# A change to a kernel

A Trainium2 kernel in raw Bass. Each change is traced through the code before it is run; then its result is given, and at the end why.

## The inputs

From the reference program:

~~~python
kernel_name = 'mk_flamingo_gated_d1_seqx_r4_21e41c'
~~~

The reference program's inputs, by name, type and shape:

~~~text
x: float32 [8, 256, 512]
ctx_2048: float32 [8, 256, 512]
g_xattn: float32 [1]
g_ffn: float32 [1]
L0_ffn_norm_w: float32 [512]
L0_ffn_gate_w: float32 [16, 512]
L0_ffn_gate_b: float32 [16]
L0_ffn_w1: float32 [16, 1024, 512]
L0_ffn_b1: float32 [16, 1024]
L0_ffn_w2: float32 [16, 512, 512]
L0_ffn_b2: float32 [16, 512]
~~~

## The kernel

This version passes the check below.

~~~python
from contextlib import ExitStack
import numpy as np
import concourse.bass as bass
from concourse import mybir
ALU = mybir.AluOpType
AF = mybir.ActivationFunctionType
F32 = mybir.dt.float32
F32R = mybir.dt.float32r
BF16 = mybir.dt.bfloat16
I32 = mybir.dt.int32
U32 = mybir.dt.uint32
AX = mybir.AxisListType.X
B = 8
S = 256
H = 512
E = 16
K = 4
M = B * S
NI = M // 128
NT = M * K // 128 + E - 1
ENDS = (72, 75)
VT = E * NI
NTP = 80
ROW = H + E
WS = 4 * 1536
NCH = 4
CW = 1536
POOL_HOTS = ()
EPS = 1e-5
LIMIT = 7.0
ALPHA = 1.702
C_ID = 0
C_SU = 128
C_IOTA = 256
C_TOK = 512
C_SEL = 528
C_CNT = 579
C_STEP = 611
C_PAD = 612
C_N = 613
def shape_constants():
    c = np.zeros((128, C_N), np.float32)
    p = np.arange(128)
    c[:, C_ID:C_ID + 128] = np.eye(128)
    c[:, C_SU:C_SU + 128] = p[:, None] < p[None, :]
    c[:, C_IOTA:C_IOTA + 256] = np.arange(256)
    c[:, C_TOK:C_TOK + NI] = 128 * np.arange(NI) + p[:, None] + 1
    sel = np.zeros((128, 3, E + 1), np.float32)
    for h in range(2):
        sel[p, h, 8 * h + p // 16] = 1
        sel[:, h, E] = p % 16
    for q in range(128):
        if q < E - 1:
            sel[q, 2, q + 1] = 1
        else:
            sel[q, 2, E] = 1000
    c[:, C_SEL:C_SEL + 51] = sel.reshape(128, 51)
    q = p[:E - 1]
    cnt = np.zeros((128, 2, E), np.float32)
    cnt[q, 0, q] = 1
    cnt[q, 1, q + 1] = 1
    cnt[q, 1, q] = -1
    c[:, C_CNT:C_CNT + 32] = cnt.reshape(128, 32)
    c[:E - 1, C_STEP] = (q + 1) % 3 - q % 3
    c[:, C_PAD] = M + 1 + p
    return c
class Line:
    def __init__(self, name, sem):
        self.name, self.sem, self.n, self.items, self.seen = name, sem, 0, [], {}
    def put(self, fn, *waits, on=None):
        if on is not None:
            on[1] += 1
            self._push(fn, waits, (on[0], 1))
            return (on[0], on[1])
        self.n += 1
        self._push(fn, waits, (self.sem, 1))
        return (self.sem, self.n)
    def dma(self, fn, chan, *waits):
        chan[1] += 16
        self._push(fn, waits, (chan[0], 16))
        return (chan[0], chan[1])
    def only(self, cond):
        self.items.append((cond, None, "if"))
    def close(self):
        self.items.append((None, None, "end"))
    def run(self, fn, *waits):
        self._push(fn, waits, None)
    def _push(self, fn, waits, inc):
        need = []
        for sem, val in waits:
            if self.seen.get(sem.name, 0) < val:
                self.seen[sem.name] = val
                need.append((sem, val))
        self.items.append((fn, need, inc))
    def emit(self, eng):
        inside = []
        for fn, need, inc in self.items:
            if inc == "if":
                inside.append(ExitStack())
                inside[-1].enter_context(eng.If(fn(eng)))
            elif inc == "end":
                inside.pop().close()
            else:
                for sem, val in need:
                    eng.wait_ge(sem, val)
                ins = fn(eng)
                if inc is not None:
                    ins.then_inc(*inc)
def build(nc, x, ctx, ctxT, gx, gf, nw, gw, gb, wts, bias, cst, out):
    with ExitStack() as es:
        rows = nc.dram_tensor("rows", (M, ROW), F32, kind="Internal").ap()
        top = [16512]
        def at(name, shape, dt, offset):
            return nc.alloc_sbuf_tensor_at(name, shape, dt, offset=offset)
        def sb(name, shape, dt=F32):
            n = int(np.prod(shape[1:])) * mybir.dt.size(dt)
            t = at(name, shape, dt, top[0])
            top[0] += (n + 31) // 32 * 32
            return t
        HI = top[0]
        RAW = HI + 12 * WS
        BIAS = RAW + 12 * WS
        REST = BIAS + 12 * CW
        Wh = at("Wh", [128, 3, WS], F32R, HI)
        Wf = at("Wf", [128, 3, WS], F32, RAW)
        Wl = at("Wl", [128, 3, WS], F32R, RAW)
        Bs = at("Bs", [128, 3, CW], F32, BIAS)
        top[0] = REST
        C = sb("C", [128, C_N])
        te = sb("te", [128, 5, NTP], I32)
        src = sb("src", [128, NTP], I32)
        dst = sb("dst", [128, NTP], I32)
        Ei = sb("Ei", [128, E], I32)
        gcol = [sb(f"gcol{i}", [128, 1]) for i in range(4)]
        ones = sb("ones", [128, 128], BF16)
        stepb = sb("stepb", [128, 128], BF16)
        cntb = sb("cntb", [128, 2, 128], BF16)
        Ni = sb("Ni", [128, E], I32)
        Ti = sb("Ti", [128, E], I32)
        Tf = sb("Tf", [128, E])
        Ee = sb("Ee", [128, E])
        Tx = sb("Tx", [128, E + 1])
        us = sb("us", [128, 3, E + 1])
        uu = sb("uu", [128, 3])
        ut = sb("ut", [128, 2, E])
        un = sb("un", [128, 2])
        Sm = sb("Sm", [128, 2, NTP])
        cm = sb("cm", [128, NTP], BF16)
        tab = sb("tab", [128, VT])
        tabT = sb("tabT", [128, 2, 128])
        iv = sb("iv", [128, NTP])
        j4 = sb("j4", [128, NTP])
        fl = [sb(f"fl{i}", [128, NTP]) for i in range(NCH)]
        Tm = sb("Tm", [128, 1])
        tail = top[0]
        xg = [sb(f"xg{i}", [128, ROW]) for i in range(4)]
        xTh = [sb(f"xTh{i}", [128, 4, 128], F32R) for i in range(2)]
        xTl = [sb(f"xTl{i}", [128, 4, 128], F32R) for i in range(2)]
        av_ = sb("av_", [128, H])
        sg = sb("sg", [128, H])
        bv_ = sb("bv_", [128, H])
        hh = sb("hh", [128, H])
        aTh = sb("aTh", [128, 4, 128], F32R)
        aTl = sb("aTl", [128, 4, 128], F32R)
        ys = [sb(f"ys{i}", [128, H]) for i in range(3)]
        small = top[0]
        top[0] = RAW + 4 * WS
        Sc = [sb(f"Sc{i}", [128, 4, H]) for i in range(2)]
        Qt = [sb(f"Qt{i}", [128, 2, H]) for i in range(2)]
        assert top[0] <= RAW + 8 * WS
        Kt = [sb(f"Kt{i}", [128, 2, H]) for i in range(2)]
        Vt = [sb(f"Vt{i}", [128, 4, S]) for i in range(2)]
        OV = sb("OV", [128, 2 * K, VT], F32R)
        assert top[0] <= BIAS
        top[0] = BIAS + 8 * CW
        OL = sb("OL", [128, 2 * K, 128], F32R)
        assert top[0] <= REST
        top[0] = HI + 4 * WS
        X = [sb(f"X{i}", [128, 2, H]) for i in range(3)]
        x1 = [sb(f"x1_{i}", [128, 2, H]) for i in range(2)]
        tt = [sb(f"tt{i}", [128, 2, ROW]) for i in range(2)]
        base = [sb(f"base{i}", [128, 2, H]) for i in range(2)]
        tTs = [sb(f"tTs{i}", [128, 4, 128]) for i in range(2)]
        nwb = sb("nwb", [128, H])
        zero = sb("zero", [128, H])
        assert top[0] <= RAW
        top[0] = tail
        gwT = sb("gwT", [128, 4, E])
        gbb = sb("gbb", [128, E])
        gg = sb("gg", [128, 2])
        tg = sb("tg", [128, 2])
        tn = sb("tn", [128, 2])
        mh = sb("mh", [128, 4])
        SUb = sb("SUb", [128, 128], BF16)
        Mac = sb("Mac", [128, B + 1, E], BF16)
        st = sb("st", [128, 2, 6])
        mv = [sb(f"mv{i}", [128, 2, 2]) for i in range(2)]
        ve = [sb(f"ve{i}", [128, 2]) for i in range(2)]
        rs = [sb(f"rs{i}", [128, 2]) for i in range(2)]
        nb = [sb(f"nb{i}", [128, 2]) for i in range(2)]
        st1 = sb("st1", [128, 2, 6])
        mv1 = [sb(f"mv1_{i}", [128, 2, 2]) for i in range(2)]
        ve1 = [sb(f"ve1_{i}", [128, 2, 2]) for i in range(2)]
        rs1 = [sb(f"rs1_{i}", [128, 2, 2]) for i in range(2)]
        c1 = [sb(f"c1_{i}", [128, 2]) for i in range(2)]
        mc = [sb(f"mc_{i}", [128, 2]) for i in range(2)]
        nt = [sb(f"nt_{i}", [128, 2]) for i in range(2)]
        Lg = sb("Lg", [128, 2, E])
        mx = sb("mx", [128, 2, 8])
        ix = sb("ix", [128, 2, 8], U32)
        dd = sb("dd", [128, 2, K])
        s1 = sb("s1", [128, 2, K])
        s2 = sb("s2", [128, 2, K])
        ex = sb("ex", [128, 2, K])
        zz = sb("zz", [128, 2])
        gk = sb("gk", [128, 2, K])
        idf = [sb(f"idf{i}", [128, 2, K]) for i in range(2)]
        oh = [sb(f"oh{i}", [128, 2, K, E]) for i in range(2)]
        og = sb("og", [128, 2, K, E])
        op = sb("op", [128, 2, K, E])
        mk = [sb(f"mk{i}", [128, 2, E], BF16) for i in range(2)]
        ms = sb("ms", [128, E], BF16)
        rr = sb("rr", [128, 2 * K])
        rh = sb("rh", [128, 2 * K], I32)
        vt = sb("vt", [128, 2 * K])
        lof = sb("lof", [128, 2 * K])
        assert max(top[0], small) <= 229368, (top[0], small)
        ps = [es.enter_context(nc.psum_tensor(f"ps{i}", [128, 512], F32)) for i in range(8)]
        sem = lambda n: es.enter_context(nc.semaphore(n))
        chans = []
        def chan(n):
            chans.append([sem(n), 0])
            return chans[-1]
        s_raw = chan("s_raw")
        s_hi = chan("s_hi")
        s_lo = chan("s_lo")
        s_yb = chan("s_yb")
        PE, ACT, DVE, POOL, SP = [Line(n, sem(n)) for n in ("pe", "act", "dve", "pool", "sp")]
        d_c = chan("d_c")
        d_c2 = chan("d_c2")
        d_x = [chan(f"d_x{i}") for i in range(3)]
        d_k = [chan(f"d_k{i}") for i in range(2)]
        d_v = [chan(f"d_v{i}") for i in range(2)]
        d_o = [chan(f"d_o{i}") for i in range(2)]
        d_r = [chan(f"d_r{i}") for i in range(2)]
        d_z = chan("d_z")
        d_w = [chan(f"d_w{i}") for i in range(3)]
        d_g = [chan(f"d_g{i}") for i in range(4)]
        d_s = chan("d_s")
        xb = x.rearrange("(b j p) h -> b p j h", j=2, p=128)
        cb = ctx.rearrange("b (j p) h -> b p j h", p=128)
        ob = out[0:M, :].rearrange("(b j p) h -> b p j h", j=2, p=128)
        rb = rows.rearrange("(b j p) h -> b p j h", j=2, p=128)
        idm = C[:, C_ID:C_ID + 128]
        iota = lambda n: C[:, C_IOTA:C_IOTA + n]
        T = {}
        was = lambda *key: [T[key]] if key in T else []
        def load_x(b):
            T["lx", b] = SP.dma(lambda e: e.dma_start(X[b % 3][:], xb[b]), d_x[b % 3], *was("x1", b - 3))
        def load_k(b):
            T["lk", b] = SP.dma(lambda e: e.dma_start(Kt[b % 2][:], cb[b]), d_k[b % 2], *was("qk", b - 2))
        def load_v(b):
            T["lv", b] = SP.dma(lambda e: e.dma_start(Vt[b % 2][:], ctxT[b]), d_v[b % 2], *was("av", b - 2))
        def ln(b):
            i = b % 2
            for j in range(2):
                t = DVE.put(lambda e, j=j: e.bn_stats(st[:, j, :], X[b % 3][:, j, :]), T["lx", b])
                yield
            for j in range(2):
                t = DVE.put(lambda e, j=j: e.bn_aggr(mv[i][:, j, :], st[:, j, :]), t, *was("nq", b - 2))
                yield
            t = DVE.put(lambda e: e.tensor_scalar(ve[i][:], mv[i][:, :, 1], EPS, None, op0=ALU.add), t)
            p = POOL.put(lambda e: e.tensor_tensor(rs[i][:], ve[i][:], mh[:, 0:2], ALU.pow), t)
            yield
            T["nb", b] = DVE.put(lambda e: e.scalar_tensor_tensor(nb[i][:], mv[i][:, :, 0], -1.0, rs[i][:], ALU.mult, ALU.mult), p)
            yield
        def norm_q(b):
            i = b % 2
            for j in range(2):
                T["q", b] = T["nq", b] = ACT.put(lambda e, j=j: e.activation(
                    Qt[i][:, j, :], X[b % 3][:, j, :], AF.Identity, bias=nb[i][:, j:j + 1], scale=rs[i][:, j:j + 1]),
                    T["nb", b], *was("qk", b - 2))
        def qk(b, cs):
            i = b % 2
            for c in cs:
                def mm(e, c=c):
                    for k in range(2):
                        m = e.matmul(ps[c % 2][:], Qt[i][:, k, 128 * c:128 * c + 128], Kt[i][:, k, :], start=(k == 0), stop=(k == 1))
                    return m
                T["qk", b] = PE.put(mm, T["q", b], T["lk", b], *was("sg", c % 2))
                T["sg", c % 2] = T["sc", b] = ACT.put(
                    lambda e, c=c: e.activation(Sc[i][:, c, :], ps[c % 2][:], AF.Sigmoid, scale=1.0 / 16.0), T["qk", b], *was("av", b - 2))
        def av(b):
            i = b % 2
            for j in range(2):
                def mm(e, j=j):
                    for c in range(4):
                        m = e.matmul(ps[2 + j][:], Vt[i][:, c, 128 * j:128 * j + 128], Sc[i][:, c, :], start=(c == 0), stop=(c == 3))
                    return m
                T["av", b] = T["avj", j] = PE.put(mm, T["sc", b], T["lv", b], *was("x1j", j))
        def add_x(b):
            for j in range(2):
                T["x1j", j] = T["x1", b] = DVE.put(
                    lambda e, j=j: e.scalar_tensor_tensor(x1[b % 2][:, j, :], ps[2 + j][:], tg[:, 0:1], X[b % 3][:, j, :], ALU.mult, ALU.add),
                    T["avj", j], T["tg"], *was("base", b - 2), *was("tn", b - 2))
        def ffn_in(b):
            i = b % 2
            for j in range(2):
                t = DVE.put(lambda e, j=j: e.bn_stats(st1[:, j, :], x1[b % 2][:, j, :]), T["x1", b])
                yield
            for j in range(2):
                t = DVE.put(lambda e, j=j: e.bn_aggr(mv1[i][:, j, :], st1[:, j, :]), t, *was("base", b - 2))
                yield
            t0 = DVE.put(lambda e: e.tensor_scalar(ve1[i][:, 0, :], mv1[i][:, :, 1], EPS, None, op0=ALU.add), t)
            yield
            t = DVE.put(lambda e: e.scalar_tensor_tensor(ve1[i][:, 1, :], ve1[i][:, 0, :], EPS, mv1[i][:, :, 1], ALU.mult, ALU.add), t0)
            p = POOL.put(lambda e: e.tensor_tensor(rs1[i][:].rearrange("p a j -> p (a j)"), ve1[i][:].rearrange("p a j -> p (a j)"), mh[:], ALU.pow), t)
            yield
            T["nt", b] = DVE.put(lambda e: e.scalar_tensor_tensor(nt[i][:], mv1[i][:, :, 0], -1.0, rs1[i][:, 1, :], ALU.mult, ALU.mult), p)
            yield
            DVE.put(lambda e: e.tensor_scalar(c1[i][:], rs1[i][:, 0, :], tg[:, 1:2], 1.0, op0=ALU.mult, op1=ALU.add), p)
            yield
            T["mc", b] = DVE.put(lambda e: e.scalar_tensor_tensor(mc[i][:], rs1[i][:, 0, :], tn[:, 1:2], mv1[i][:, :, 0], ALU.mult, ALU.mult), p)
            yield
        def norm_t(b):
            i = b % 2
            for j in range(2):
                T["tn", b] = ACT.put(lambda e, j=j: e.activation(tt[i][:, j, 0:H], x1[b % 2][:, j, :], AF.Identity, bias=nt[i][:, j:j + 1],
                                                                 scale=rs1[i][:, 1, j:j + 1]), T["nt", b], *was("st_row", b - 2))
            for j in range(2):
                T["t", b] = POOL.put(lambda e, j=j: e.tensor_tensor(tt[i][:, j, 0:H], tt[i][:, j, 0:H], nwb[:], ALU.mult), T["tn", b])
            for j in range(2):
                T["base", b] = POOL.put(lambda e, j=j: e.tensor_scalar(base[i][:, j, :], x1[b % 2][:, j, :], c1[i][:, j:j + 1],
                                                                      mc[i][:, j:j + 1], op0=ALU.mult, op1=ALU.add),
                                        T["mc", b], *was("st_base", b - 2))
            T["st_base", b] = SP.dma(lambda e: e.dma_start(ob[b], base[i][:]), d_o[i], T["base", b])
        def logits(b):
            i = b % 2
            for j in range(2):
                def tr(e, j=j):
                    for c in range(4):
                        m = e.transpose(ps[4 + j][:, 128 * c:128 * c + 128], tt[i][:, j, 128 * c:128 * c + 128], idm)
                    return m
                t = PE.put(tr, T["t", b], *was("tTc", j))
                T["tTc", j] = ACT.put(lambda e, j=j: e.copy(tTs[j][:], ps[4 + j][:].rearrange("p (c t) -> p c t", c=4)), t, *was("lgm", j))
            for j in range(2):
                def mm(e, j=j):
                    for c in range(4):
                        m = e.matmul(ps[6][:, 16 * j:16 * j + 16], tTs[j][:, c, :], gwT[:, c, :], start=(c == 0), stop=(c == 3))
                    return m
                T["lgm", j] = T["lg", b] = PE.put(mm, T["tTc", j], *was("lgr"))
        def choose(b):
            i = b % 2
            t = T[("lgr",)] = DVE.put(lambda e: e.tensor_tensor(Lg[:], ps[6][:, 0:32].rearrange("p (j e) -> p j e", j=2),
                                                               gbb[:].unsqueeze(1).broadcast_to((128, 2, E)), ALU.add), T["lg", b])
            yield
            for j in range(2):
                t2 = DVE.put(lambda e, j=j: e.max(mx[:, j, :], Lg[:, j, :]), t)
                yield
            td = DVE.put(lambda e: e.tensor_tensor(dd[:], mx[:, :, 0:K], mx[:, :, 0:1].broadcast_to((128, 2, K)), ALU.subtract), t2)
            ACT.put(lambda e: e.activation(s1[:], dd[:], AF.Sigmoid), td)
            ts = ACT.put(lambda e: e.activation(s2[:], dd[:], AF.Sigmoid, scale=-1.0), td)
            yield
            for j in range(2):
                t2 = DVE.put(lambda e, j=j: e.max_index(ix[:, j, :], mx[:, j, :], Lg[:, j, :]), t2)
                yield
            t = DVE.put(lambda e: e.tensor_copy(idf[i][:], ix[:, :, 0:K]), t2)
            yield
            to = DVE.put(lambda e: e.tensor_tensor(
                oh[i][:].rearrange("p j k e -> p (j k) e"), idf[i][:].rearrange("p j k -> p (j k)").unsqueeze(2).broadcast_to((128, 2 * K, E)),
                iota(E).unsqueeze(1).broadcast_to((128, 2 * K, E)), ALU.is_equal), t)
            yield
            def red(e):
                with nc.allow_low_precision(reason="counts up to 4"):
                    return e.tensor_reduce(mk[i][:], oh[i][:].rearrange("p j k e -> p j e k"), AX, ALU.add)
            t = T["mk", b] = DVE.put(red, to, *was("pm", b - 2))
            p = POOL.put(lambda e: e.tensor_tensor(ms[:], mk[i][:, 0, :], mk[i][:, 1, :], ALU.add), t)
            T["mac", b + 1] = POOL.put(lambda e: e.tensor_tensor(Mac[:, b + 1, :], Mac[:, b, :], ms[:], ALU.add), p)
            yield
            t = DVE.put(lambda e: e.reciprocal(s2[:], s2[:]), ts)
            yield
            t = DVE.put(lambda e: e.tensor_tensor(ex[:], s1[:], s2[:], ALU.mult), t)
            yield
            t = DVE.put(lambda e: e.tensor_reduce(zz[:], ex[:], AX, ALU.add), t)
            yield
            t = DVE.put(lambda e: e.reciprocal(zz[:], zz[:]), t)
            yield
            t = DVE.put(lambda e: e.scalar_tensor_tensor(gk[:], ex[:], tg[:, 1:2], zz[:].unsqueeze(2).broadcast_to((128, 2, K)),
                                                         ALU.mult, ALU.mult), t)
            yield
            t = DVE.put(lambda e: e.tensor_tensor(
                og[:].rearrange("p j k e -> p (j k) e"), oh[i][:].rearrange("p j k e -> p (j k) e"),
                gk[:].rearrange("p j k -> p (j k)").unsqueeze(2).broadcast_to((128, 2 * K, E)), ALU.mult), t)
            yield
            t = DVE.put(lambda e: e.tensor_reduce(tt[i][:, :, H:ROW], og[:].rearrange("p j k e -> p j e k"), AX, ALU.add), t,
                        *was("st_row", b - 2))
            T["st_row", b] = SP.dma(lambda e: e.dma_start(rb[b], tt[i][:]), d_r[i], t, T["t", b])
            yield
        def before(b):
            i = b % 2
            def mm(e):
                e.matmul(ps[6][:, 32:48], SUb[:], mk[i][:, 0, :], start=True, stop=False)
                e.matmul(ps[6][:, 32:48], ones[:], Mac[:, b, :], start=False, stop=True)
                e.matmul(ps[6][:, 48:64], SUb[:], mk[i][:, 1, :], start=True, stop=False)
                e.matmul(ps[6][:, 48:64], ones[:], Mac[:, b, :], start=False, stop=False)
                return e.matmul(ps[6][:, 48:64], ones[:], mk[i][:, 0, :], start=False, stop=True)
            T["pm", b] = PE.put(mm, T["mk", b], T["mac", b], T["consts"], *was("prr"))
        def rank(b):
            i = b % 2
            t = T[("prr",)] = DVE.put(lambda e: e.tensor_tensor(
                op[:], oh[i][:], ps[6][:, 32:64].rearrange("p (j e) -> p j e", j=2).unsqueeze(2).broadcast_to((128, 2, K, E)), ALU.mult),
                T["pm", b])
            yield
            tr = DVE.put(lambda e: e.tensor_reduce(rr[:], op[:].rearrange("p j k e -> p (j k) e"), AX, ALU.add), t)
            yield
            th = DVE.put(lambda e: e.tensor_scalar(rh[:], rr[:], 1.0 / 128, -127.0 / 256, op0=ALU.mult, op1=ALU.add), tr)
            yield
            T["vt", b] = DVE.put(lambda e: e.scalar_tensor_tensor(vt[:], idf[i][:].rearrange("p j k -> p (j k)"), float(NI), rh[:],
                                                                  ALU.mult, ALU.add), th, *was("ov", b - 1))
            yield
            T["lo", b] = DVE.put(lambda e: e.scalar_tensor_tensor(lof[:], rh[:], -128.0, rr[:], ALU.mult, ALU.add), th)
            yield
        def one_hots(b):
            for q in range(2 * K):
                T["ol", b] = DVE.put(lambda e, q=q: e.tensor_scalar(OL[:, q, :], iota(128), lof[:, q:q + 1], None, op0=ALU.is_equal),
                                     T["lo", b], *was("tb", b - 1))
                yield
                n = 2 * b + q // K
                eng = POOL if q in POOL_HOTS else DVE
                T["ov" + eng.name, b] = eng.put(lambda e, q=q, n=n: e.tensor_scalar(
                    OV[:, q, :], iota(VT), vt[:, q:q + 1], C[:, C_TOK + n:C_TOK + n + 1], op0=ALU.is_equal, op1=ALU.mult),
                    T["vt", b], *was("tb", b - 1))
                yield
            T["ov", b] = T["ovpool", b] if POOL_HOTS else T["ovdve", b]
        def table(b):
            def mm(e):
                for q in range(2 * K):
                    m = e.matmul(ps[7][:, 0:VT], OL[:, q, :], OV[:, q, :], start=(b == 0 and q == 0), stop=(b == B - 1 and q == 2 * K - 1))
                return m
            T["tb", b] = PE.put(mm, T["ol", b], T["ovdve", b], T["ov", b])
        def load_w(e_, *w):
            s_ = e_ % 3
            SP.dma(lambda e: e.dma_start(Wf[:, s_, :], wts[e_]), d_w[s_], *w)
            SP.dma(lambda e: e.dma_start(Bs[:, s_, :], bias[e_:e_ + 1, :].partition_broadcast(128)), d_w[s_])
        def landed(e_):
            SP.run(lambda e: e.wait_ge(d_w[e_ % 3][0], 32 * (e_ // 3 + 1)))
            SP.run(lambda e: e.sem_inc(s_raw[0], 1))
        SP.dma(lambda e: e.dma_start(C[:], cst), d_c)
        SP.dma(lambda e: e.dma_start(gg[:, 0:1], gx.partition_broadcast(128)), d_c)
        T["ld"] = SP.dma(lambda e: e.dma_start(gg[:, 1:2], gf.partition_broadcast(128)), d_c)
        load_x(0)
        load_k(0)
        load_v(0)
        SP.dma(lambda e: e.dma_start(nwb[:], nw.partition_broadcast(128)), d_c2)
        SP.dma(lambda e: e.dma_start(gwT[:], gw), d_c2)
        T["ld2"] = SP.dma(lambda e: e.dma_start(gbb[:], gb.partition_broadcast(128)), d_c2)
        load_x(1)
        load_k(1)
        load_v(1)
        load_x(2)
        t = ACT.put(lambda e: e.activation(tg[:], gg[:], AF.Tanh), T["ld"])
        T["tg"] = ACT.put(lambda e: e.activation(tn[:], gg[:], AF.Tanh, scale=-1.0), T["ld"])
        T["mh"] = POOL.put(lambda e: e.memset(mh[:], -0.5))
        DVE.put(lambda e: e.memset(ones[:], 1.0))
        DVE.put(lambda e: e.memset(Mac[:, 0, :], 0.0))
        DVE.put(lambda e: e.memset(Tx[:, E:E + 1], 1.0))
        t = DVE.put(lambda e: e.memset(zero[:], 0.0))
        T["zero"] = SP.dma(lambda e: e.dma_start(out[M:M + 128, :], zero[:]), d_z, t)
        DVE.put(lambda e: e.tensor_copy(SUb[:], C[:, C_SU:C_SU + 128]), T["ld"])
        T["consts"] = T["mac", 0] = DVE.put(lambda e: e.tensor_copy(stepb[:], C[:, C_STEP:C_STEP + 1].broadcast_to((128, 128))), T["ld"])
        def weave(*gens):
            gens = list(gens)
            while gens:
                for g in list(gens):
                    if next(g, gens) is gens:
                        gens.remove(g)
        POOL.run(lambda e: None, T["mh"])
        weave(ln(0))
        norm_q(0)
        DVE.run(lambda e: None, T["ld2"], T["tg"])
        PE.run(lambda e: None, T["ld"], T["ld2"])
        POOL.run(lambda e: None, T["ld2"])
        on = lambda f, b: [f(b)] if 0 <= b < B else []
        for s_ in range(B + 3):
            if s_ < B:
                qk(s_, (0, 1))
            if 0 <= s_ - 2 < B:
                norm_t(s_ - 2)
            if s_ < B:
                qk(s_, (2, 3))
            if 2 <= s_ + 2 < B:
                load_k(s_ + 2)
            if s_ >= 3:
                before(s_ - 3)
                weave(rank(s_ - 3))
                weave(one_hots(s_ - 3))
            if s_ + 1 < B:
                weave(ln(s_ + 1))
                norm_q(s_ + 1)
            if 0 <= s_ - 1 < B:
                av(s_ - 1)
                add_x(s_ - 1)
            if s_ >= 3:
                table(s_ - 3)
            if 0 <= s_ - 2 < B:
                logits(s_ - 2)
            if 1 <= s_ and s_ + 2 < B:
                load_x(s_ + 2)
            if 1 <= s_ and s_ + 1 < B:
                load_v(s_ + 1)
            if s_ == 3:
                load_w(0)
                landed(0)
            weave(*on(ffn_in, s_ - 1), *on(choose, s_ - 2))
        for c in range(NCH):
            w = slice(c * CW, c * CW + CW)
            t = ACT.put(lambda e, w=w: e.copy(Wh[:, 0, w], Wf[:, 0, w]), (s_raw[0], 1), on=s_hi)
            T["lo0"] = POOL.put(lambda e, w=w: e.tensor_tensor(Wl[:, 0, w], Wf[:, 0, w], Wh[:, 0, w].bitcast(F32), ALU.subtract), t, on=s_lo)
        t = PE.put(lambda e: e.matmul(ps[6][:, 64:64 + E], ones[:], Mac[:, B, :], start=True, stop=True), T["mac", B])
        t = DVE.put(lambda e: e.tensor_scalar(Ni[:], ps[6][:, 64:64 + E], 127.0, None, op0=ALU.add), t)
        t = DVE.put(lambda e: e.tensor_scalar(Ti[:], Ni[:], 7, None, op0=ALU.arith_shift_right), t)
        t = DVE.put(lambda e: e.tensor_scalar(Tf[:], Ti[:], 1.0, None, op0=ALU.max), t)
        tf = t
        t = DVE.put(lambda e: e.tensor_tensor_scan(Ee[:], Tf[:], Tf[:], 0.0, ALU.add, ALU.bypass), t)
        te_ = t
        t = DVE.put(lambda e: e.tensor_tensor(Tx[:, 0:E], Ee[:], Tf[:], ALU.subtract), t)
        t = DVE.put(lambda e: e.tensor_tensor(us[:], C[:, C_SEL:C_SEL + 51].rearrange("p (c e) -> p c e", c=3),
                                             Tx[:].unsqueeze(1).broadcast_to((128, 3, E + 1)), ALU.mult), t)
        t = DVE.put(lambda e: e.tensor_reduce(uu[:], us[:], AX, ALU.add), t)
        for c in range(2):
            ts = DVE.put(lambda e, c=c: e.tensor_scalar(Sm[:, c, :], iota(NTP), uu[:, c:c + 1], None, op0=ALU.is_equal), t)
        tc = DVE.put(lambda e: e.tensor_scalar(cm[:], iota(NTP), uu[:, 2:3], None, op0=ALU.is_ge), t)
        p = ACT.put(lambda e: e.copy(tab[:], ps[7][:, 0:VT]), T["tb", B - 1])
        def mm(e):
            for c in range(2):
                m = e.transpose(ps[4][:, 128 * c:128 * c + 128], tab[:, 128 * c:128 * c + 128], idm)
            return m
        p = PE.put(mm, p, T["tTc", 0])
        p = ACT.put(lambda e: e.copy(tabT[:], ps[4][:, 0:256].rearrange("p (c t) -> p c t", c=2)), p)
        def mm(e):
            for c in range(2):
                m = e.matmul(ps[6][:, 0:NTP], tabT[:, c, :], Sm[:, c, :], start=(c == 0), stop=(c == 1))
            return m
        p = PE.put(mm, p, ts, tf, T[("prr",)], T[("lgr",)])
        T["src"] = DVE.put(lambda e: e.tensor_scalar(src[:], ps[6][:, 0:NTP], -1.0, 0.0, op0=ALU.add, op1=ALU.max), p)
        t = DVE.put(lambda e: e.tensor_scalar(iv[:], ps[6][:, 0:NTP], 0.0, C[:, C_PAD:C_PAD + 1], op0=ALU.is_equal, op1=ALU.mult), p)
        T["dst"] = DVE.put(lambda e: e.scalar_tensor_tensor(dst[:], ps[6][:, 0:NTP], -1.0, iv[:], ALU.add, ALU.add), t)
        def mm(e):
            e.matmul(ps[5][:, 0:NTP], ones[:], cm[:], start=True, stop=True)
            return e.matmul(ps[5][:, NTP:2 * NTP], stepb[:], cm[:], start=True, stop=True)
        p = PE.put(mm, tc, T["tTc", 1])
        DVE.put(lambda e: e.tensor_copy(te[:, 0:2, :], ps[5][:, 0:2 * NTP].rearrange("p (a t) -> p a t", a=2)), p)
        T["tabs"] = DVE.put(lambda e: e.tensor_scalar(te[:, 2, :], ps[5][:, 0:NTP], 4.0, 4.0, op0=ALU.mult, op1=ALU.add), p)
        T["ends"] = DVE.put(lambda e: e.tensor_copy(Ei[:], Ee[:]), te_)
        t = DVE.put(lambda e: e.tensor_tensor(ut[:], C[:, C_CNT:C_CNT + 32].rearrange("p (c e) -> p c e", c=2),
                                             Tf[:].unsqueeze(1).broadcast_to((128, 2, E)), ALU.mult), tf)
        t = DVE.put(lambda e: e.tensor_reduce(un[:], ut[:], AX, ALU.add), t)
        t = DVE.put(lambda e: e.tensor_copy(cntb[:], un[:].unsqueeze(2).broadcast_to((128, 2, 128))), t)
        def mm(e):
            e.matmul(ps[5][:, 160:160 + NTP], cntb[:, 0, :], cm[:], start=True, stop=True)
            return e.matmul(ps[5][:, 240:240 + NTP], cntb[:, 1, :], cm[:], start=True, stop=True)
        p = PE.put(mm, t)
        t = DVE.put(lambda e: e.tensor_tensor(j4[:], iota(NTP), ps[5][:, 160:160 + NTP], ALU.subtract), p)
        tn_ = DVE.put(lambda e: e.tensor_scalar(Tm[:], Tf[:, 0:1], -1.0, None, op0=ALU.add))
        tn_ = DVE.put(lambda e: e.tensor_scalar(iv[:], ps[5][:, 240:240 + NTP], Tm[:, 0:1], 1.0, op0=ALU.add, op1=ALU.max), p, T["dst"], tn_)
        t = DVE.put(lambda e: e.tensor_scalar(j4[:], j4[:], 4.0, None, op0=ALU.mult), t)
        for m_ in range(NCH):
            t = DVE.put(lambda e, m_=m_: e.scalar_tensor_tensor(fl[m_][:], iv[:], float(m_ + 1), j4[:], ALU.mult, ALU.is_le), t, tn_)
        for m_ in range(1, NCH):
            t = DVE.put(lambda e, m_=m_: e.tensor_tensor(fl[0][:], fl[0][:], fl[m_][:], ALU.add), t)
        t = DVE.put(lambda e: e.tensor_tensor(fl[0][:], fl[0][:], te[:, 2, :], ALU.add), t, T["tabs"])
        T["cp"] = DVE.put(lambda e: e.tensor_scalar(te[:, 3, :], fl[0][:], float(NCH * E), None, op0=ALU.min), t)
        load_w(1, T["av", B - 1])
        load_w(2, T["av", B - 1], T["tb", B - 1])
        def refill(e_):
            def w(e):
                v = e.value_load(Ei[0:1, e_ - 3:e_ - 2], min_val=1, max_val=NT)
                e.wait_ge(s_yb[0], v)
            SP.run(w, T["ends"])
            load_w(e_)
        landed(1)
        landed(2)
        for e_ in range(3, E):
            refill(e_)
            landed(e_)
        def gather(t):
            w = was("tx", t - 4) + was("gc", t - 4) + ([T["src"], T["st_row", B - 1], T["st_row", B - 2]] if t < 4 else [])
            T["ga", t] = POOL.dma(lambda e: e.indirect_dma_start(
                xg[t % 4][:], None, rows, bass.IndirectOffsetOnAxis(src[:, t:t + 1], axis=0)), d_g[t % 4], *w)
        def scatter(t):
            w = was("sca", t - 1) if t else [T["dst"], T["st_base", B - 1], T["st_base", B - 2], T["zero"]]
            T["sca", t] = POOL.dma(lambda e: e.indirect_dma_start(
                out, bass.IndirectOffsetOnAxis(dst[:, t:t + 1], axis=0), ys[t % 3][:], None, compute_op=ALU.add), d_s, T["ys", t], *w)
        R = {}
        def slot(e, t, load=False):
            if load:
                R[e, t] = e.value_load(te[0:1, 1, t:t + 1], min_val=0, max_val=2)
            return R[e, t]
        PX, PA, PB_, PT, PY = ps[0], ps[1], ps[2], ps[3], ps[4]
        PASSES = ((0, 0), (1, 0), (0, 1))
        def chunks(e, t):
            g0 = e.value_load(te[0:1, 3, t:t + 1], min_val=NCH, max_val=NCH * E)
            g1 = e.value_load(te[0:1, 3, t + 1:t + 2], min_val=NCH, max_val=NCH * E)
            return g0, g1
        def place(g):
            return slice(None), bass.ds((g >> 2) % 3, 1), bass.ds((g % NCH) * CW, CW)
        ACT.run(lambda e: None, T["st_base", B - 1], T["st_row", B - 1], T["st_base", B - 2], T["st_row", B - 2], T["zero"])
        def make_hi(t):
            def f(e):
                g0, g1 = chunks(e, t)
                with e.If(g0 < g1):
                    with e.Fori(g0, g1) as g:
                        e.wait_ge(s_raw[0], e.snap((g >> 2) + 1))
                        w = place(g)
                        e.copy(Wh[w], Wf[w]).then_inc(s_hi[0], 1)
            ACT.run(f, T["cp"])
        def make_lo(t):
            def f(e):
                g0, g1 = chunks(e, t)
                with e.If(g0 < g1):
                    with e.Fori(g0, g1) as g:
                        e.wait_ge(s_hi[0], e.snap(g + 1))
                        w = place(g)
                        e.tensor_tensor(Wl[w], Wf[w], Wh[w].bitcast(F32), ALU.subtract).then_inc(s_lo[0], 1)
            POOL.run(f, T["cp"])
        def trans_x(t):
            i = t % 2
            def tr(e):
                for c in range(4):
                    m = e.transpose(PX[:, 128 * c:128 * c + 128], xg[t % 4][:, 128 * c:128 * c + 128], idm)
                return m
            T["tx", t] = PE.put(tr, T["ga", t], *(was("xTl", t - 1) if t else [T["sc", B - 1]]))
            px = PX[:].rearrange("p (c t) -> p c t", c=4)
            k = ACT.put(lambda e: e.copy(xTh[i][:], px), T["tx", t], *was("l1b", t - 2))
            T["xTl", t] = DVE.put(lambda e: e.tensor_tensor(xTl[i][:], px, xTh[i][:].bitcast(F32), ALU.subtract), k)
        def gate(t):
            def gc(e):
                r = e.value_load(te[0:1, 0, t:t + 1], min_val=0, max_val=E - 1)
                return e.copy(gcol[t % 4][:], xg[t % 4][:, H:ROW][:, bass.ds(r, 1)])
            T["gc", t] = ACT.put(gc, T["ga", t], T["tabs"], *was("ys", t - 4))
        def product(e, P_, lh, r, col):
            n = 0
            for c in range(4):
                for xl, wl in PASSES:
                    at_ = CW * c + col
                    m = e.matmul(P_[:], lh[xl][:, c, :], (Wh, Wl)[wl][:, bass.ds(r, 1), at_:at_ + H], start=(n == 0), stop=(n == 11))
                    n += 1
            return m
        def l1(t, half):
            P_ = (PA, PB_)[half]
            def mm(e):
                if half == 0:
                    made = e.value_load(te[0:1, 2, t:t + 1], min_val=NCH, max_val=NCH * E)
                    slot(e, t, True)
                    e.wait_ge(s_lo[0], made)
                return product(e, P_, (xTh[t % 2], xTl[t % 2]), slot(e, t), H * half)
            T["l1" + "ab"[half], t] = PE.put(mm, T["xTl", t], T["tabs"], *was("h" + "ab"[half], t - 1))
        def act_a(t):
            def f(e):
                r = slot(e, t, True)
                return e.tensor_tensor(av_[:], PA[:], Bs[:, bass.ds(r, 1), 0:H], ALU.add)
            k = T["ha", t] = DVE.put(f, T["l1a", t], T["tabs"], *was("h", t - 1), *was("sg", t - 1))
            k = DVE.put(lambda e: e.tensor_scalar(av_[:], av_[:], LIMIT, None, op0=ALU.min), k)
            T["a", t] = k
        def sigm(t):
            T["sg", t] = ACT.put(lambda e: e.activation(sg[:], av_[:], AF.Sigmoid, scale=ALPHA), T["a", t], *was("h", t - 1))
        def act_b(t):
            k = T["hb", t] = DVE.put(lambda e: e.tensor_tensor(bv_[:], PB_[:], Bs[:, bass.ds(slot(e, t), 1), H:2 * H], ALU.add),
                                     T["l1b", t])
            k = DVE.put(lambda e: e.tensor_scalar(bv_[:], bv_[:], LIMIT, -LIMIT, op0=ALU.min, op1=ALU.max), k)
            k = DVE.put(lambda e: e.scalar_tensor_tensor(bv_[:], bv_[:], 1.0, av_[:], ALU.add, ALU.mult), k)
            T["h", t] = DVE.put(lambda e: e.tensor_tensor(hh[:], bv_[:], sg[:], ALU.mult), k, T["sg", t], *was("ta", t - 1))
        def trans_a(t):
            def tr(e):
                for c in range(4):
                    m = e.transpose(PT[:, 128 * c:128 * c + 128], hh[:, 128 * c:128 * c + 128], idm)
                return m
            T["ta", t] = PE.put(tr, T["h", t], *was("aTl", t - 1))
            pt = PT[:].rearrange("p (c t) -> p c t", c=4)
            k = ACT.put(lambda e: e.copy(aTh[:], pt), T["ta", t], *was("l2", t - 1))
            T["aTl", t] = DVE.put(lambda e: e.tensor_tensor(aTl[:], pt, aTh[:].bitcast(F32), ALU.subtract), k)
        def l2(t):
            T["l2", t] = PE.put(lambda e: product(e, PY, (aTh, aTl), slot(e, t, t + 1 in ENDS), 2 * H), T["aTl", t], *was("yb", t - 1))
        def out_y(t):
            y = ys[t % 3]
            T["yb", t] = DVE.put(lambda e: e.tensor_tensor(y[:], PY[:], Bs[:, bass.ds(slot(e, t, t + 1 in ENDS), 1), 2 * H:CW], ALU.add),
                                 T["l2", t], *was("sca", t - 3), on=s_yb)
            T["ys", t] = ACT.put(lambda e: e.activation(y[:], y[:], AF.Copy, scale=gcol[t % 4][:]), T["yb", t], T["gc", t])
        gather(0)
        gather(1)
        gather(2)
        trans_x(0)
        gate(0)
        def start(t):
            l1(t, 0)
            act_a(t)
            if t >= 1:
                trans_a(t - 1)
            if t + 3 < NT:
                gather(t + 3)
            if t + 1 < NT:
                trans_x(t + 1)
                gate(t + 1)
            sigm(t)
            make_hi(t)
            make_lo(t)
            l1(t, 1)
            act_b(t)
            if t >= 1:
                l2(t - 1)
                out_y(t - 1)
                scatter(t - 1)
        def finish(t):
            trans_a(t - 1)
            l2(t - 1)
            out_y(t - 1)
            scatter(t - 1)
            POOL.run(lambda e: None, T["sca", t - 1], *[T["ga", u] for u in range(t, min(t + 3, NT))])
        tiles = (PE, ACT, DVE, POOL)
        def only(t, more):
            def cond(e):
                n = e.value_load(Ei[0:1, E - 1:E], min_val=1, max_val=NT)
                return n > t if more else n <= t
            for line in tiles:
                line.only(cond)
        def close(n=1):
            for line in tiles * n:
                line.close()
        for t in range(NT):
            if t in ENDS:
                kept = [(line.n, dict(line.seen)) for line in tiles], [c[1] for c in chans], dict(T)
                only(t, False)
                finish(t)
                close()
                for line, (n, seen) in zip(tiles, kept[0]):
                    line.n, line.seen = n, seen
                for c, n in zip(chans, kept[1]):
                    c[1] = n
                T.clear()
                T.update(kept[2])
                if t != ENDS[0]:
                    close()
                only(t, True)
            start(t)
        finish(NT)
        close()
        block = es.enter_context(nc.Block())
        @block.sync
        def _(e):
            SP.emit(e)
        @block.scalar
        def _(e):
            ACT.emit(e)
        @block.gpsimd
        def _(e):
            POOL.emit(e)
        @block.vector
        def _(e):
            DVE.emit(e)
        @block.tensor
        def _(e):
            PE.emit(e)
def lay_out(x, ctx_2048, g_xattn, g_ffn, L0_ffn_norm_w, L0_ffn_gate_w, L0_ffn_gate_b, L0_ffn_w1, L0_ffn_b1, L0_ffn_w2, L0_ffn_b2):
    f = lambda a: np.asarray(a)
    w1 = f(L0_ffn_w1).reshape(E, H, 2, 4, 128)
    w2 = f(L0_ffn_w2).reshape(E, H, 4, 128)
    wts = np.empty((E, 128, 4, 3, H), np.float32)
    wts[:, :, :, 0:2] = w1.transpose(0, 4, 3, 2, 1)
    wts[:, :, :, 2] = w2.transpose(0, 3, 2, 1)
    b1 = f(L0_ffn_b1).reshape(E, H, 2)
    bias = np.concatenate([b1[:, :, 0], b1[:, :, 1], f(L0_ffn_b2)], axis=1)
    ctxT = f(ctx_2048).transpose(0, 2, 1).reshape(B, 4, 128, S).transpose(0, 2, 1, 3)
    gw = f(L0_ffn_gate_w).reshape(E, 4, 128).transpose(2, 1, 0)
    return dict(x=f(x).reshape(M, H), ctx=f(ctx_2048), ctxT=ctxT, gx=f(g_xattn), gf=f(g_ffn), nw=f(L0_ffn_norm_w), gw=gw,
                gb=f(L0_ffn_gate_b), wts=wts.reshape(E, 128, WS), bias=bias, cst=shape_constants())
def kernel(**inputs):
    import concourse.bacc as _bacc
    from concourse.bass_utils import run_bass_kernel_spmd as _run
    nc = _bacc.Bacc("TRN2", target_bir_lowering=False, num_devices=1)
    arrays, args = {}, {}
    for name, a in lay_out(**inputs).items():
        a = np.ascontiguousarray(a)
        arrays[f"in_{name}"] = a
        args[name] = nc.dram_tensor(f"in_{name}", a.shape, mybir.dt.from_np(a.dtype), kind="ExternalInput").ap()
    args["out"] = nc.dram_tensor("out_0", (M + 128, H), F32, kind="ExternalOutput").ap()
    build(nc, **args)
    r = _run(nc, [arrays], core_ids=[0])
    return r.results[0]["out_0"][:M].reshape(B, S, H)
~~~

## The check

Each version is built for the chip and then run in the instruction-level simulator with its race detector on. The run must end, and the outputs must be finite and agree with the reference within bounds. A version can fail by a data race, a semaphore race, a deadlock, NaN or inf, wrong values, a read of memory that it has not written, or a refusal by the build. The simulator fills memory that was never written with NaN and refuses most reads of bytes that still belong to an earlier tile. The race detector takes semaphore waits and drains, with what follows from them, as order. Queue order serves between TensorE's matmuls and transposes, except in the row-tile case below; on another engine it does not order a compute instruction's write after an earlier compute instruction's read, whatever the distance. It also counts as data races, when nothing orders them, two engines on one PSUM bank and 32-partition quadrant, reads included; two matmuls from different row tiles of one tiling mode into one bank and quadrant; and two Pool instructions in which different Q7 cores both read or both write the same 16 partitions, the cores being counted from each operand's start partition. A wait on an engine's compute instruction covers its earlier compute instructions. Most reads of SBUF or PSUM bytes last written under another tensor's name are refused, padding included.

## Change 1, to the kernel above

~~~diff
--- before.py
+++ after.py
@@ -25,7 +25,7 @@
 WS = 4 * 1536
 NCH = 4
 CW = 1536
-POOL_HOTS = ()
+POOL_HOTS = (3, 7)
 EPS = 1e-5
 LIMIT = 7.0
 ALPHA = 1.702
@@ -165,7 +165,7 @@
         ys = [sb(f"ys{i}", [128, H]) for i in range(3)]
         small = top[0]
         top[0] = RAW + 4 * WS
-        Sc = [sb(f"Sc{i}", [128, 4, H]) for i in range(2)]
+        Sc = sb("Sc", [128, 4, H])
         Qt = [sb(f"Qt{i}", [128, 2, H]) for i in range(2)]
         assert top[0] <= RAW + 8 * WS
         Kt = [sb(f"Kt{i}", [128, 2, H]) for i in range(2)]
@@ -238,6 +238,7 @@
         PE, ACT, DVE, POOL, SP = [Line(n, sem(n)) for n in ("pe", "act", "dve", "pool", "sp")]
         d_c = chan("d_c")
         d_c2 = chan("d_c2")
+        d_gg = chan("d_gg")
         d_x = [chan(f"d_x{i}") for i in range(3)]
         d_k = [chan(f"d_k{i}") for i in range(2)]
         d_v = [chan(f"d_v{i}") for i in range(2)]
@@ -289,13 +290,13 @@
                     return m
                 T["qk", b] = PE.put(mm, T["q", b], T["lk", b], *was("sg", c % 2))
                 T["sg", c % 2] = T["sc", b] = ACT.put(
-                    lambda e, c=c: e.activation(Sc[i][:, c, :], ps[c % 2][:], AF.Sigmoid, scale=1.0 / 16.0), T["qk", b], *was("av", b - 2))
+                    lambda e, c=c: e.activation(Sc[:, c, :], ps[c % 2][:], AF.Sigmoid, scale=1.0 / 16.0), T["qk", b], *was("av", b - 1))
         def av(b):
             i = b % 2
             for j in range(2):
                 def mm(e, j=j):
                     for c in range(4):
-                        m = e.matmul(ps[2 + j][:], Vt[i][:, c, 128 * j:128 * j + 128], Sc[i][:, c, :], start=(c == 0), stop=(c == 3))
+                        m = e.matmul(ps[2 + j][:], Vt[i][:, c, 128 * j:128 * j + 128], Sc[:, c, :], start=(c == 0), stop=(c == 3))
                     return m
                 T["av", b] = T["avj", j] = PE.put(mm, T["sc", b], T["lv", b], *was("x1j", j))
         def add_x(b):
@@ -333,6 +334,8 @@
                 T["base", b] = POOL.put(lambda e, j=j: e.tensor_scalar(base[i][:, j, :], x1[b % 2][:, j, :], c1[i][:, j:j + 1],
                                                                       mc[i][:, j:j + 1], op0=ALU.mult, op1=ALU.add),
                                         T["mc", b], *was("st_base", b - 2))
+        def store_base(b):
+            i = b % 2
             T["st_base", b] = SP.dma(lambda e: e.dma_start(ob[b], base[i][:]), d_o[i], T["base", b])
         def logits(b):
             i = b % 2
@@ -394,8 +397,11 @@
             yield
             t = DVE.put(lambda e: e.tensor_reduce(tt[i][:, :, H:ROW], og[:].rearrange("p j k e -> p j e k"), AX, ALU.add), t,
                         *was("st_row", b - 2))
-            T["st_row", b] = SP.dma(lambda e: e.dma_start(rb[b], tt[i][:]), d_r[i], t, T["t", b])
-            yield
+            T["gates", b] = t
+            yield
+        def store_rows(b):
+            i = b % 2
+            T["st_row", b] = SP.dma(lambda e: e.dma_start(rb[b], tt[i][:]), d_r[i], T["gates", b], T["t", b])
         def before(b):
             i = b % 2
             def mm(e):
@@ -416,7 +422,7 @@
             th = DVE.put(lambda e: e.tensor_scalar(rh[:], rr[:], 1.0 / 128, -127.0 / 256, op0=ALU.mult, op1=ALU.add), tr)
             yield
             T["vt", b] = DVE.put(lambda e: e.scalar_tensor_tensor(vt[:], idf[i][:].rearrange("p j k -> p (j k)"), float(NI), rh[:],
-                                                                  ALU.mult, ALU.add), th, *was("ov", b - 1))
+                                                                  ALU.mult, ALU.add), th, *was("ov", b - 1, "pool"))
             yield
             T["lo", b] = DVE.put(lambda e: e.scalar_tensor_tensor(lof[:], rh[:], -128.0, rr[:], ALU.mult, ALU.add), th)
             yield
@@ -424,20 +430,17 @@
             for q in range(2 * K):
                 T["ol", b] = DVE.put(lambda e, q=q: e.tensor_scalar(OL[:, q, :], iota(128), lof[:, q:q + 1], None, op0=ALU.is_equal),
                                      T["lo", b], *was("tb", b - 1))
-                yield
                 n = 2 * b + q // K
-                eng = POOL if q in POOL_HOTS else DVE
-                T["ov" + eng.name, b] = eng.put(lambda e, q=q, n=n: e.tensor_scalar(
+                eng = POOL if q in POOL_HOTS and b >= B - 2 else DVE
+                T["ov", b, eng.name] = eng.put(lambda e, q=q, n=n: e.tensor_scalar(
                     OV[:, q, :], iota(VT), vt[:, q:q + 1], C[:, C_TOK + n:C_TOK + n + 1], op0=ALU.is_equal, op1=ALU.mult),
                     T["vt", b], *was("tb", b - 1))
-                yield
-            T["ov", b] = T["ovpool", b] if POOL_HOTS else T["ovdve", b]
         def table(b):
             def mm(e):
                 for q in range(2 * K):
                     m = e.matmul(ps[7][:, 0:VT], OL[:, q, :], OV[:, q, :], start=(b == 0 and q == 0), stop=(b == B - 1 and q == 2 * K - 1))
                 return m
-            T["tb", b] = PE.put(mm, T["ol", b], T["ovdve", b], T["ov", b])
+            T["tb", b] = PE.put(mm, T["ol", b], T["ov", b, "dve"], *was("ov", b, "pool"))
         def load_w(e_, *w):
             s_ = e_ % 3
             SP.dma(lambda e: e.dma_start(Wf[:, s_, :], wts[e_]), d_w[s_], *w)
@@ -445,77 +448,89 @@
         def landed(e_):
             SP.run(lambda e: e.wait_ge(d_w[e_ % 3][0], 32 * (e_ // 3 + 1)))
             SP.run(lambda e: e.sem_inc(s_raw[0], 1))
-        SP.dma(lambda e: e.dma_start(C[:], cst), d_c)
-        SP.dma(lambda e: e.dma_start(gg[:, 0:1], gx.partition_broadcast(128)), d_c)
-        T["ld"] = SP.dma(lambda e: e.dma_start(gg[:, 1:2], gf.partition_broadcast(128)), d_c)
         load_x(0)
+        SP.dma(lambda e: e.dma_start(gg[:, 0:1], gx.partition_broadcast(128)), d_gg)
+        T["gg"] = SP.dma(lambda e: e.dma_start(gg[:, 1:2], gf.partition_broadcast(128)), d_gg)
         load_k(0)
         load_v(0)
+        T["ld"] = SP.dma(lambda e: e.dma_start(C[:], cst), d_c)
+        load_x(1)
+        load_k(1)
         SP.dma(lambda e: e.dma_start(nwb[:], nw.partition_broadcast(128)), d_c2)
         SP.dma(lambda e: e.dma_start(gwT[:], gw), d_c2)
         T["ld2"] = SP.dma(lambda e: e.dma_start(gbb[:], gb.partition_broadcast(128)), d_c2)
-        load_x(1)
-        load_k(1)
         load_v(1)
-        load_x(2)
-        t = ACT.put(lambda e: e.activation(tg[:], gg[:], AF.Tanh), T["ld"])
-        T["tg"] = ACT.put(lambda e: e.activation(tn[:], gg[:], AF.Tanh, scale=-1.0), T["ld"])
         T["mh"] = POOL.put(lambda e: e.memset(mh[:], -0.5))
+        t = DVE.put(lambda e: e.memset(nt[0][:], 0.0))
+        ACT.put(lambda e: e.activation(nt[1][:], nt[0][:], AF.Sigmoid), t)
         DVE.put(lambda e: e.memset(ones[:], 1.0))
         DVE.put(lambda e: e.memset(Mac[:, 0, :], 0.0))
         DVE.put(lambda e: e.memset(Tx[:, E:E + 1], 1.0))
         t = DVE.put(lambda e: e.memset(zero[:], 0.0))
         T["zero"] = SP.dma(lambda e: e.dma_start(out[M:M + 128, :], zero[:]), d_z, t)
-        DVE.put(lambda e: e.tensor_copy(SUb[:], C[:, C_SU:C_SU + 128]), T["ld"])
-        T["consts"] = T["mac", 0] = DVE.put(lambda e: e.tensor_copy(stepb[:], C[:, C_STEP:C_STEP + 1].broadcast_to((128, 128))), T["ld"])
         def weave(*gens):
             gens = list(gens)
             while gens:
                 for g in list(gens):
                     if next(g, gens) is gens:
                         gens.remove(g)
+        def make_first(c):
+            w = slice(c * CW, c * CW + CW)
+            t = ACT.put(lambda e: e.copy(Wh[:, 0, w], Wf[:, 0, w]), (s_raw[0], 1), on=s_hi)
+            T["lo0"] = POOL.put(lambda e: e.tensor_tensor(Wl[:, 0, w], Wf[:, 0, w], Wh[:, 0, w].bitcast(F32), ALU.subtract), t, on=s_lo)
         POOL.run(lambda e: None, T["mh"])
         weave(ln(0))
         norm_q(0)
+        ACT.put(lambda e: e.activation(tg[:], gg[:], AF.Tanh), T["gg"])
+        T["tg"] = ACT.put(lambda e: e.activation(tn[:], gg[:], AF.Tanh, scale=-1.0))
+        DVE.put(lambda e: e.tensor_copy(SUb[:], C[:, C_SU:C_SU + 128]), T["ld"])
+        T["consts"] = T["mac", 0] = DVE.put(lambda e: e.tensor_copy(stepb[:], C[:, C_STEP:C_STEP + 1].broadcast_to((128, 128))))
         DVE.run(lambda e: None, T["ld2"], T["tg"])
         PE.run(lambda e: None, T["ld"], T["ld2"])
         POOL.run(lambda e: None, T["ld2"])
         on = lambda f, b: [f(b)] if 0 <= b < B else []
-        for s_ in range(B + 3):
-            if s_ < B:
-                qk(s_, (0, 1))
-            if 0 <= s_ - 2 < B:
-                norm_t(s_ - 2)
-            if s_ < B:
-                qk(s_, (2, 3))
-            if 2 <= s_ + 2 < B:
-                load_k(s_ + 2)
-            if s_ >= 3:
-                before(s_ - 3)
-                weave(rank(s_ - 3))
-                weave(one_hots(s_ - 3))
-            if s_ + 1 < B:
-                weave(ln(s_ + 1))
-                norm_q(s_ + 1)
-            if 0 <= s_ - 1 < B:
-                av(s_ - 1)
-                add_x(s_ - 1)
-            if s_ >= 3:
-                table(s_ - 3)
-            if 0 <= s_ - 2 < B:
-                logits(s_ - 2)
-            if 1 <= s_ and s_ + 2 < B:
-                load_x(s_ + 2)
-            if 1 <= s_ and s_ + 1 < B:
-                load_v(s_ + 1)
-            if s_ == 3:
+        for b in range(B + 1):
+            if b < B:
+                qk(b, (0, 1))
+            weave(*on(ffn_in, b - 1), *on(rank, b - 2))
+            if b >= 1:
+                norm_t(b - 1)
+            if b < B:
+                qk(b, (2, 3))
+            if b >= 2:
+                one_hots(b - 2)
+            if b >= 1:
+                logits(b - 1)
+            if b >= 2:
+                table(b - 2)
+            if b + 2 < B:
+                load_x(b + 2)
+                load_k(b + 2)
+            if b >= 1:
+                store_base(b - 1)
+            weave(*on(ln, b + 1))
+            weave(*on(choose, b - 1))
+            if b == B:
+                load_w(1, T["av", B - 1])
+            if b >= 1:
+                store_rows(b - 1)
+            if b + 1 < B:
+                norm_q(b + 1)
+            if 3 <= b < 3 + NCH:
+                make_first(b - 3)
+            if b < B:
+                av(b)
+                add_x(b)
+            if b >= 1:
+                before(b - 1)
+            if b + 2 < B:
+                load_v(b + 2)
+            if b == 1:
                 load_w(0)
                 landed(0)
-            weave(*on(ffn_in, s_ - 1), *on(choose, s_ - 2))
-        for c in range(NCH):
-            w = slice(c * CW, c * CW + CW)
-            t = ACT.put(lambda e, w=w: e.copy(Wh[:, 0, w], Wf[:, 0, w]), (s_raw[0], 1), on=s_hi)
-            T["lo0"] = POOL.put(lambda e, w=w: e.tensor_tensor(Wl[:, 0, w], Wf[:, 0, w], Wh[:, 0, w].bitcast(F32), ALU.subtract), t, on=s_lo)
+        weave(rank(B - 1))
+        one_hots(B - 1)
+        table(B - 1)
         t = PE.put(lambda e: e.matmul(ps[6][:, 64:64 + E], ones[:], Mac[:, B, :], start=True, stop=True), T["mac", B])
         t = DVE.put(lambda e: e.tensor_scalar(Ni[:], ps[6][:, 64:64 + E], 127.0, None, op0=ALU.add), t)
         t = DVE.put(lambda e: e.tensor_scalar(Ti[:], Ni[:], 7, None, op0=ALU.arith_shift_right), t)
@@ -570,19 +585,12 @@
             t = DVE.put(lambda e, m_=m_: e.tensor_tensor(fl[0][:], fl[0][:], fl[m_][:], ALU.add), t)
         t = DVE.put(lambda e: e.tensor_tensor(fl[0][:], fl[0][:], te[:, 2, :], ALU.add), t, T["tabs"])
         T["cp"] = DVE.put(lambda e: e.tensor_scalar(te[:, 3, :], fl[0][:], float(NCH * E), None, op0=ALU.min), t)
-        load_w(1, T["av", B - 1])
-        load_w(2, T["av", B - 1], T["tb", B - 1])
         def refill(e_):
             def w(e):
                 v = e.value_load(Ei[0:1, e_ - 3:e_ - 2], min_val=1, max_val=NT)
                 e.wait_ge(s_yb[0], v)
             SP.run(w, T["ends"])
             load_w(e_)
-        landed(1)
-        landed(2)
-        for e_ in range(3, E):
-            refill(e_)
-            landed(e_)
         def gather(t):
             w = was("tx", t - 4) + was("gc", t - 4) + ([T["src"], T["st_row", B - 1], T["st_row", B - 2]] if t < 4 else [])
             T["ga", t] = POOL.dma(lambda e: e.indirect_dma_start(
@@ -689,6 +697,12 @@
         gather(0)
         gather(1)
         gather(2)
+        landed(1)
+        load_w(2, T["tb", B - 1], T["ga", 0], T["ga", 1], T["ga", 2])
+        landed(2)
+        for e_ in range(3, E):
+            refill(e_)
+            landed(e_)
         trans_x(0)
         gate(0)
         def start(t):
~~~

### Trace

1. Hunks in order, no judgement.
- `POOL_HOTS = (3, 7)`.
- `Sc` becomes one tensor, so Qt, Kt, Vt and OV move down 8192 bytes. Its write now waits `was("av", b - 1)`.
- New channel `d_gg`.
- `norm_t` splits off `store_base`; `choose` splits off `store_rows` through `T["gates", b]`.
- `rank` waits `was("ov", b - 1, "pool")`. `one_hots` becomes a plain function and uses Pool only for b >= 6. `table` waits on both keys.
- Loads are reordered. A dummy Sigmoid on `nt` is added, and Tanh moves after `norm_q(0)`.
- The main loop is reordered to B + 1 trips plus a tail, with `make_first` in trips 3..6.
- `load_w(1)` moves to trip 8. `load_w(2)` and the refills move after gathers 0..2.

2. Layout. One weight slot is 4*WS = 24576 bytes. From RAW: Sc 24576..32768, Qt ..40960, Kt ..49152, Vt ..57344, OV ..65536, and BIAS is at 73728. Both asserts hold. Slot 1 (24576..49152) holds Sc, Qt and Kt; slot 2 holds Vt and OV. OL sits at BIAS+12288, in bias slot 2.

3. Does `load_w(1, T["av", B - 1])`, issued before table(7), overwrite live data? Wf slot 1 covers Sc, Qt and Kt, last read by qk(7) and av(7), both PE work under that ticket. Bs slot 1 is BIAS+6144..12288, below OL. OV is in slot 2, whose load waits `T["tb", B - 1]`. Closed.

4. Single Sc. Trip b writes `Sc[:, c, :]` after `was("av", b - 1)`. av(b-1) was queued in trip b-1, and its last ticket is j=1. av(b) waits `T["sc", b]` from c=3. For b=0 there is no earlier reader. Ordered.

5. Input loads.
- Trip b `load_x(b+2)` reuses X[(b-1)%3] and waits x1(b-1), set in trip b-1.
- `load_k(b+2)` waits qk(b), whose chunks 2,3 are already put.
- `load_v(b+2)` stands after av(b).
- Trip 0 loads x2 and k2; trip 5 loads the last, 7. Trip 0's ln(1) uses lx(1) from the prologue.

All present.

6. Prologue.
- `gg` has its own channel, full count 32, waited before Tanh. The second Tanh has no wait but follows on ACT after the same DMA wait, and reads only gg.
- C is waited by DVE at the SUb copy and by PE; ln(0), norm_q(0) and qk need none of it. The stepb copy follows the SUb wait.
- The dummy reads nt[0] and writes nt[1]. DVE rewrites nt[0] in ffn_in(0), behind x1(0), av(0) on PE, and sc(0) on ACT. That ACT ticket is later than the dummy, so it covers it.

7. Bank ps6. Trip b runs rank(b-2), whose first op reads columns 32:64 on DVE, then logits(b-1), which writes 0:32 on PE before table(b-2). Is the `prr` read ordered before those matmuls? The waits of logits are tTc and lgr. Backwards: tTc (ACT) waits the transposes (PE), they wait `T["t", b-1]` (POOL), which waits tn (ACT), which waits `T["nt", b-1]` (DVE). In `weave(ffn_in, rank)` the prr op is put in round 1 and nt in round 7, so nt's ticket covers prr. Trip 8 has ffn_in(7) with rank(6), the same.
Next, before(b-1) waits mk(b-1), a DVE ticket later than the lgr read, plus prr. rank(b-1) waits pm(b-1). After the loop, rank(7) precedes table(7), whose `T["ol", 7]` wait holds PE before the Mac count matmul into ps6[64:80]. No collision.

8. Accumulation bits in ps6: each group starts and stops before the next starts, so a `start=True` clear spoils nothing open. The Trainium skill's PSUM page says the clear takes bits over the bank, not data. ps7 keeps its own chain over all 64 matmuls, alone in its bank.

9. vt rewritten without the old DVE wait. For b <= 6, vt(b) waits th, whose `tr` wait is on a DVE ticket later than the OV reads of b-1, which covers them. For b=7, `was("ov", 6, "pool")` exists and covers Pool's q=7 and q=3. vt(6) has no Pool reader before it.
OV: Pool writes rows 3 and 7 after tb(b-1). table(6) and table(7) wait ol, dve (last q=6) and pool. Pool never waits for C itself, but its vt wait follows DVE's `T["ld"]` wait, so C is ordered. Operands are SBUF with fp32 pointer scalars; no PSUM is touched.

10. Two-deep buffers.
- choose(b-1) writes idf/oh[(b-1)%2], last read by rank(b-3) in trip b-1.
- mk waits pm(b-3), from trip b-2.
- tt(b-1) waits st_row(b-3), put in trip b-2, and base waits st_base(b-3).
- x1(b) waits base(b-2) and tn(b-2), both from trip b-1.
- `ms` is rewritten by Pool after its read in the preceding choose. The new write waits mk, which follows lg, then `T["t", b-1]` on POOL, later than that Mac add. Ordered.
- `st`: ln(b)'s ve op waited its bn_aggr ticket before ln(b+1).

Nothing open.

11. `make_first`. load_w(0) and landed(0) are queued at b=1, and s_raw reaches 1. Trips 3..6 give c=0..3, so s_hi=4 and s_lo=4, the same totals. Pool's in-place Wl over Wf waits s_hi after ACT's read of the chunk. Wh slot 0 is below HI+4*WS, so X and x1 are clear.

12. Overlay at `tail`: gather(0) writes xg0 over gwT, gg, Mac and others. It waits `T["src"]`, a DVE ticket behind PE, ACT and table(7). table(7) holds Pool's last vt read, and the PE count matmul holds `T["mac", 8]`. All small-tensor readers are under these. Rows and base stores: st_row 6,7 and st_base 6,7 are waited as before, and earlier ones through the tt and base reuse.

13. SP queue. landed(1) waits d_w[1]=32. load_w(2) waits tb(7) and d_g[0..2] >= 16. Can gather(4) meet the d_g[0] wait instead? It is issued only after tx(0), which waited 16, so 16 is always gather(0)'s. Deadlock? Gathers 0..2 need src and the row stores, which SP issued in trips 7 and 8. landed(2) then gives s_raw=3, and the refills wait s_yb as before. Every other ticket is taken from an earlier put, so one sequential order satisfies all queues.

14. Generators: `one_hots` has no yield left and is called plainly. rank, ln, choose and ffn_in still yield and are woven. `T["gates"]` exists before store_rows. Keys with three parts match between writer and `was`.

15. No fault was found. The riskiest new access is logits(b-1) writing ps6 ahead of table(b-2), with DVE's rank read in the same bank. It closes by the `T["nt", b]` wait in norm_t, put after prr in the weave. Next is the early `load_w(1)`, closed by the smaller Sc, which brings Kt into slot 1. The forecast is a pass.

Verdict before the run: it passes the check (chance of passing: 88 in 100).

### Result

The version passed the check.

## Why change 1 passed

A near version failed with a semaphore race:

~~~text
SemaphoreRace: Activation (I-468) waits for semaphore $110 d_c2 >= 32, which can be met by SP (I-180) (incremented it to 16), SP (I-181) (incremented it to 32) and also by SP (I-188) (incremented it to 64), SP (I-189) (incremented it to 80): on hardware the wait may pass after either.
~~~

From that version to this one:

~~~diff
--- before.py
+++ after.py
@@ -239,4 +239,5 @@
         d_c = chan("d_c")
         d_c2 = chan("d_c2")
+        d_gg = chan("d_gg")
         d_x = [chan(f"d_x{i}") for i in range(3)]
         d_k = [chan(f"d_k{i}") for i in range(2)]
@@ -449,6 +450,6 @@
             SP.run(lambda e: e.sem_inc(s_raw[0], 1))
         load_x(0)
-        SP.dma(lambda e: e.dma_start(gg[:, 0:1], gx.partition_broadcast(128)), d_c2)
-        T["gg"] = SP.dma(lambda e: e.dma_start(gg[:, 1:2], gf.partition_broadcast(128)), d_c2)
+        SP.dma(lambda e: e.dma_start(gg[:, 0:1], gx.partition_broadcast(128)), d_gg)
+        T["gg"] = SP.dma(lambda e: e.dma_start(gg[:, 1:2], gf.partition_broadcast(128)), d_gg)
         load_k(0)
         load_v(0)
~~~

The place where this version could most easily break is the split of the early loads. The Tanh on `gg` now runs soon after `norm_q(0)`, while later loads are still in flight.

The near version put both `gg` loads on `d_c2`. The ACT wait was then `d_c2 >= 32`. The `nwb`, `gwT` and `gbb` loads use the same semaphore, and nothing makes SP hold them until the `gg` loads are complete. The message says so: the wait for 32 "can be met by" the increments to 16 and 32 "and also by" those to 64 and 80.

The Trainium skill's DMA page gives the chip side. Up to 16 engines finish independently, so increments of two DMAs sharing a semaphore can fill the count before the first has landed.

Here `d_gg = chan("d_gg")` carries only the two `gg` loads, and `T["gg"]` waits for 32, its full total. The three loads left on `d_c2` are awaited through `T["ld2"]` at 48, again the full total. `d_c` now carries only `C`, awaited at 16. The rule is that a wait below the final count is safe only if each later increment is ordered behind it or behind the increments that it counts; it comes from the message and that page.

The trace in hindsight. The forecast was right. Step 6 decided it: "`gg` has its own channel, full count 32, waited before Tanh", though it did not say that sharing `d_c2` would be the fault.

Step 12 says "table(7) holds Pool's last vt read". Pool's last one-hot is q = 7 of b = 7, and table(7) waits for it through `*was("ov", b, "pool")`, so the words are true.

Step 7 says "nt in round 7". Two bn_stats, two bn_aggr, ve1 0 and ve1 1 take rounds 1 to 6, so nt is round 7: correct.

Step 15 misnames one reason: it says the early `load_w(1)` is "closed by the smaller Sc". The smaller `Sc` only moves `Kt` into slot 1; what closes the load is its wait on `T["av", B - 1]`, as step 3 says. The pass settles, for the checker, the ps6 order of step 7 and the single `Sc` of step 4. The chip was not run.

To carry over. When early loads are reordered or regrouped over DMA semaphores, check for each wait that its value is the channel's full count, or that every later increment on that channel is ordered behind the wait or behind the increments that the wait counts.
